# A change to a kernel

A Trainium2 kernel in raw Bass. Each change is traced through the code before it is run; then its result is given, and at the end why.

## The inputs

From the reference program:

~~~python
kernel_name = 'mk_gnn_resnorm_d4_gnn_r32_1283e8'
~~~

The reference program's inputs, by name, type and shape:

~~~text
x: float32 [50000, 128]
src: int32 [25000]
dst: int32 [25000]
edge_attr_16: float32 [25000, 16]
edge_type_8: int32 [25000]
edge_weight: float32 [25000]
edge_weight1: float32 [25000, 1]
L0_gnn_Wl0: float32 [128, 128]
L0_gnn_bl0: float32 [128]
L0_gnn_Wr0: float32 [128, 128]
L0_gnn_Wl1: float32 [128, 128]
L0_gnn_bl1: float32 [128]
L0_gnn_Wr1: float32 [128, 128]
L0_gnn_Wl2: float32 [128, 128]
L0_gnn_bl2: float32 [128]
L0_gnn_Wr2: float32 [128, 128]
L1_gnn_bond_W: float32 [16, 128]
L1_gnn_bond_b: float32 [128]
L1_gnn_eps: float32 [1]
L1_gnn_W1: float32 [128, 256]
L1_gnn_b1: float32 [256]
L1_gnn_W2: float32 [256, 128]
L1_gnn_b2: float32 [128]
L2_gnn_t: float32 [128]
L2_gnn_W1: float32 [128, 128]
L2_gnn_b1: float32 [128]
L2_gnn_g1: float32 [128]
L2_gnn_be1: float32 [128]
L2_gnn_W2: float32 [128, 128]
L2_gnn_b2: float32 [128]
L2_gnn_g2: float32 [128]
L2_gnn_be2: float32 [128]
L2_gnn_Wt: float32 [128, 128]
L2_gnn_bt: float32 [128]
L3_gnn_W1: float32 [8, 128, 128]
L3_gnn_loop_w1: float32 [128, 128]
L3_gnn_b1: float32 [128]
L3_gnn_W2: float32 [8, 128, 128]
L3_gnn_loop_w2: float32 [128, 128]
L3_gnn_b2: float32 [128]
~~~

## The kernel

This version passes the check below. Parts that the changes do not touch are left out, as marked.

~~~python
from contextlib import ExitStack
import concourse.bass as bass
from concourse import mybir
F32 = mybir.dt.float32
F16 = mybir.dt.float16
I32 = mybir.dt.int32
U16 = mybir.dt.uint16
ALU = mybir.AluOpType
ACT = mybir.ActivationFunctionType
AX = mybir.AxisListType
P = 128
N, E, D = 50000, 25000, 128
TILES = -(-E // P)
LAST = E - (TILES - 1) * P
BATCH = 7
BATCHES = TILES // BATCH
RING = 4
HALF = 512
PAIR = 2 * HALF
ROWS = HALF // P
LW = 2
WORD = 1 << 16
NPAIR = -(-N // PAIR)
NHALF = 2 * NPAIR
BLOCKS = PAIR // P
TOP = N - PAIR
EVERY = 3
GROUP = 2
MORE = 2
AHEAD = RING - 1
REL = 8
LATER = 2
DE = 16
HT = TILES // 2
# ... lines 35 to 40 stand in the diff
    def __init__(self, kind, layer, source, out, res=None, relu=False, norm=False):
        self.kind, self.layer, self.source, self.out = kind, layer, source, out
        self.res, self.relu, self.norm = res, relu, norm
class Counted:
    def __init__(self, semaphore, base):
        self.semaphore, self.base = semaphore, base
class StepSemaphores:
    PAIRS = ("loaded", "put", "feature_stored", "residual", "scaled_stored", "dinv_loaded")
# ... lines 49 to 55 stand in the diff
            totals[name] += total * used
            return at
        def pair(name, total, used=True):
            return [one(f"{name}{a}", total, used) for a in range(2)]
        rows, last, gin, gcn, two = part == 0, part >= 2, part == 3, part >= 4, part == 5
        self.loaded, self.stored = pair("loaded", 16 * NPAIR), pair("put", 16 * NPAIR)
        self.batch_in = one("taken", 0 if rel else BATCHES + gin)
        self.hi_done = one("high", (1 + rel) * BATCHES)
        self.lo_done = one("low", (1 + rel) * BATCHES)
        self.every_ready = one("every", NHALF)
        self.out_done = one("out", NHALF)
        self.feature_done = one("feature", NHALF)
        self.rows_done = one("rows", NHALF)
        self.rows_copied = one("rows_copied", NHALF)
        self.turned = one("turned", NHALF, rows or two)
        self.turn_copied = one("turn_copied", NHALF, rows or two)
        self.agg_done = one("agg", NHALF, rows and not rel)
        self.feature_stored = pair("feature_stored", 16 * NPAIR, not last or two)
        self.scaled_stored = pair("scaled_stored", 16 * NPAIR, gin)
        self.scaled = one("scaled", NPAIR, gin or part == 4)
        self.dinv_loaded = pair("dinv_loaded", 16 * NPAIR, gcn)
        self.gain_step, self.gained = one("gain_step", NPAIR, gcn), one("gained", NPAIR, gcn)
        self.bn2, self.var2, self.std2 = one("bn2", NPAIR, two), one("var2", NPAIR, two), one("std2", NPAIR, two)
        self.rstd2, self.moved2, self.normed2 = one("rstd2", NPAIR, two), one("moved2", NPAIR, two), one("normed2", NPAIR, two)
        self.sum_made = one("sum_made", NHALF, two)
        self.hidden_made = one("hidden_made", 2 * NHALF, gin)
        self.hidden_done = one("hidden_done", 2 * NHALF, gin)
        self.emb_done = one("emb_done", 2 * BATCHES + 2, gin)
        self.emb_used = one("emb_used", 2 * BATCHES + 4, gin)
        self.gelu_done = one("gelu_done", BATCHES + 1, gin)
# ... lines 86 to 91 stand in the diff
        self.moved = one("moved", NPAIR, last)
        self.normed = one("normed", NPAIR, last)
        self.copied = one("copied", BATCHES + 1, rel)
        self.et_done = one("turned_edges", 2 * (BATCHES + 2), rel)
        self.masked_done = one("masked_done", REL * (2 * BATCHES + 1), rel)
        self.masked_used = one("masked_used", REL * (2 * BATCHES + 1), rel)
class RoundSemaphores:
    def __init__(self, weights_in, weights_before, oh_ready, oh_used):
        self.weights_in, self.weights_before = weights_in, weights_before
        self.oh_ready, self.oh_used = oh_ready, oh_used
ROUNDS = [
    Round(SAGE, 0, "x", "s1", relu=True),
    Round(SAGE, 1, "s1", "s2", relu=True),
    Round(SAGE, 2, "s2", "x1", res="x", norm=True),
    Round(GIN, 0, "x1", "x2", res="x1", norm=True),
    Round(GCN, 1, "s1", "s2", relu=True, norm=True),
    Round(GCN, 2, "s2", "x3", res="x2", relu=True, norm=True),
    Round(RGCN, 1, "x3", "s1", relu=True),
    Round(RGCN, 2, "s1", "out", res="x3", norm=True),
]
NROUNDS = len(ROUNDS)
def part_of(rd):
    return {(SAGE, 0): 0, (SAGE, 1): 1, (SAGE, 2): 2, (RGCN, 1): 1, (RGCN, 2): 2, (GIN, 0): 3, (GCN, 1): 4, (GCN, 2): 5}[rd.kind, rd.layer]
def build_gnn(nc, A, out_ap, rounds=ROUNDS):
    ctx = ExitStack()
    with ctx:
        def sb(name, shape, dt=F32):
            return ctx.enter_context(nc.sbuf_tensor(name, shape, dt))
        def ps(name, shape):
            return ctx.enter_context(nc.psum_tensor(name, shape, F32))
        def sem(name):
            return ctx.enter_context(nc.semaphore(name))
        def flat(ap):
            return ap.rearrange("p a d -> p (a d)")
        dram = {"x": A["x"], "out": out_ap}
        feature = [nc.dram_tensor(f"feature{k}", (NHALF, P, HALF), F32, kind="Internal").ap() for k in range(2)]
        list2_dram = nc.dram_tensor("list2_scratch", (NHALF + 1, LW), U16, kind="Internal").ap()
        for name in ("s1", "s2", "x1", "x2", "x3"):
            dram[name] = nc.dram_tensor(f"node_{name}", (N, D), F32, kind="Internal").ap()
        type_dram = nc.dram_tensor("type_scratch", (BATCHES, BATCH * P), F16, kind="Internal").ap()
        dinv_dram = nc.dram_tensor("dinv_scratch", (NHALF, HALF), F32, kind="Internal").ap()
        raw = sb("raw", [P, RING * BATCH, D])
        msg = sb("msg", [P, TILES, 2 * D], F16)
        edge_v = sb("edge_v", [P, BATCH, D])
        attr_now = sb("attr_now", [P, P])
        src_i = sb("src_i", [P, TILES], I32)
        dst_f = sb("dst_f", [P, TILES])
        ew = sb("ew", [P, TILES])
        ew1 = sb("ew1", [P, TILES])
        type_in = sb("type_in", [P, RING, BATCH * P], F16)
        ecol = sb("ecol", [P, TILES, 4], F16)
        onehot = sb("onehot", [P, 2 * EVERY + MORE * GROUP, HALF], F16)
        h_in = sb("h_in", [P, BLOCKS, D])
        h_t = sb("h_t", [P, 2, HALF])
        agg_t = sb("agg_t", [P, 2, HALF])
        res_in = sb("res_in", [P, BLOCKS, D])
        u = sb("u", [P, BLOCKS, D])
        v_ring = sb("v_ring", [P, 2 * BLOCKS, D])
        v, o2 = v_ring[:, 0:BLOCKS, :], v_ring[:, BLOCKS:2 * BLOCKS, :]
        o = sb("o", [P, BLOCKS, D])
        hid = sb("hid", [P, 2, 2, HALF])
        more_masked = sb("more_masked", [P, REL - 4, HALF])
        masked = [hid[:, k // 2, k % 2, :] for k in range(4)] + [more_masked[:, k, :] for k in range(REL - 4)]
        total = hid[:, 0, :, :].rearrange("p q (k d) -> p (q k) d", d=D)
        stats = [sb(f"stats{n}", [P, BLOCKS, 6]) for n in range(2)]
# ... lines 157 to 162 stand in the diff
        inv_e = sb("inv_e", [P, TILES])
        sage_bias = sb("sage_bias", [P, 3])
        dinv = sb("dinv", [P, NHALF * 4])
        w = sb("w", [P, REL + 1, D])
        bond = sb("bond", [P, BATCH, D])
        bias = sb("bias", [P, D])
        gain = sb("gain", [P, D])
        shift = sb("shift", [P, D])
        b1_col = sb("b1_col", [P, 2])
        one_eps = sb("one_eps", [P, 1])
        t_col = sb("t_col", [P, 1])
        t_rep = sb("t_rep", [P, P])
        bt = sb("bt", [P, D])
        col_i = h_t[:, 0, :].bitcast(I32)
        lane_i = agg_t[:, 0, 0:2 * P].bitcast(I32)
        odd_i = agg_t[:, 1, 0:2 * NPAIR + 2].bitcast(I32)
        row_i = sb("row_i", [P, 1], I32)
        base_i = sb("base_i", [P, NHALF], I32)
        colf = sb("colf", [P, P])
        rowf = sb("rowf", [P, 1])
        iota = sb("iota", [P, HALF], F16)
        basef = sb("basef", [P, NHALF])
        negbase = sb("negbase", [P, NHALF])
        ident = sb("ident", [P, P])
        ones = sb("ones", [P, P])
        lists2 = sb("lists2", [1, (NHALF + 1) * LW], U16)
        words = lists2[:, :].bitcast(I32)
        dst_i = flat(res_in[:, 0:2, :])[:, 0:TILES].bitcast(I32)
        etype_f = flat(o[:, 2:4, :])[:, 0:TILES]
        etype_i = flat(res_in[:, 2:4, :])[:, 0:TILES].bitcast(I32)
        dst_rows = res_in[0:HT, 4:6, :].bitcast(I32)
        before, diag = (edge_v[:, k, :] for k in range(2))
        touch = edge_v[0:HT, 3:7, 0:NHALF]
        list2_f = sb("list2_f", [NHALF + 1, LW])
        list2_rows = sb("list2_rows", [NHALF + 1, LW], U16)
        whole = sb("whole", [NHALF, 1], I32)
        tile_no, odd_f = flat(v[:, 2:4, :])[:, 0:TILES], flat(v[:, 4:6, :])[:, 0:2 * NPAIR + 2]
        chosen, mirror = t_rep[0:NHALF, 0:NHALF + 1], bt[:, :]
        RUN = 2 * P
        tiles_dst = flat(v[0:HT, 0:2, :])
        same, run = hid[0:HT, 0, 0, 0:RUN], hid[0:HT, 0, 0, RUN:2 * RUN]
        tiles_back, same_back = hid[0:HT, 0, 1, 0:RUN], hid[0:HT, 0, 1, RUN:2 * RUN]
        run_back, run_ones = hid[0:HT, 1, 0, 0:RUN], hid[0:HT, 1, 0, RUN:2 * RUN]
        ends = hid[0:HT, 1, 1, 0:4 * HT]
        earlier_m, later_m = (more_masked[0:HT, k, 0:2 * TILES].rearrange("p (q t) -> p q t", q=2) for k in range(2))
        run_wide = more_masked[0:HT, 2, :].rearrange("p (k e) -> p k e", e=P)
        equal = more_masked[0:HT, 3, 0:TILES]
        back_sb = more_masked[:, 3, TILES:2 * TILES]
        at_first, at_last = flat(o2[:, 0:2, :])[:, 0:TILES], flat(o2[:, 2:4, :])[:, 0:TILES]
# ... lines 212 to 297 left out
        def is_last(it):
            return isinstance(it, int) and it == NPAIR - 1
        def exists(it):
            return not isinstance(it, int) or 0 <= it < NPAIR
# ... lines 302 to 320 left out
        def wait_apart(eng, semaphore, value):
            if isinstance(semaphore, Counted):
                semaphore, value = semaphore.semaphore, value + semaphore.base
            eng.wait_ge(semaphore, value)
            eng.sem_inc(passed, 1)
# ... lines 326 to 328 left out
        def half_of(it, a):
            return (0 if isinstance(it, int) and it == NPAIR - 1 else it * (-PAIR) + TOP) + a * HALF
# ... lines 331 to 340 left out
        def wait(eng, counted, value):
            if not isinstance(value, int) or value > 0:
                eng.wait_ge(counted.semaphore, value + counted.base)
        def run_steps(eng, step, end=NPAIR - 1, begin=2, extra=1):
# ... lines 345 to 348 left out
            for it in range(end, NPAIR + extra):
                step(it)
        def all_stored(eng, r):
            for counted_ in S[r].stored + (S[r].scaled_stored if rounds[r].kind == GIN else []) + (
                    S[r].feature_stored if part_of(rounds[r]) == 5 else []):
                wait(eng, counted_, 16 * NPAIR)
        def pair_list(eng, kind, row):
            first, second, third = packed(words[0:1, bass.ds(row, 3)], kind)
            i1 = group_of(eng, second)
            return ((tile_in(eng, first), group_of(eng, first), i1),
                    (tile_in(eng, second), i1, group_of(eng, third), tile_in(eng, third))), (first, second, third)
        def later_list(eng, kind, row):
            items, (first, second, third) = pair_list(eng, kind, row)
            return (batch_in_word(eng, second), batch_in_word(eng, first), batch_in_word(eng, third)), items
        def odd_list(eng, kind, row):
            items, (first, second, third) = pair_list(eng, kind, row)
            return (batch_in_word(eng, second), batch_in_word(eng, first)), items
        def single_list(eng, kind, row):
            first, second = packed(words[0:1, bass.ds(row, 2)], kind)
            return tile_in(eng, first), group_of(eng, first), group_of(eng, second)
# ... lines 369 to 380 left out
        def _(sp):
# ... lines 382 to 397 left out
            def sage(r, rd, k):
# ... lines 399 to 416 left out
                def residual(it, a):
                    if not exists(it):
                        return
                    wait(sp, q.sum_made if k == 5 else q.rows_copied, it * 2 + (a - 1))
                    sp.dma_start(half_buf(res_in, a), half_rows(res_rows, it, a)).then_inc(q.res_loaded[a].semaphore, 16)
                def store_scaled(it):
                    if not exists(it):
                        return
                    for a in range(2):
                        if isinstance(it, int) and it == NPAIR - 1:
# ... lines 427 to 434 left out
                def next_weights():
# ... lines 436 to 438 left out
                    if k == 4:
                        wait(sp, q.gained, NPAIR)
# ... lines 441 to 447 left out
                def store_table(it, a):
                    if not exists(it):
                        return
                    if isinstance(it, int) and it == NPAIR - 1 and a == 0:
                        next_weights()
                    if isinstance(it, int) and it == NPAIR - 1:
# ... lines 454 to 457 left out
                def store_rows(it):
                    if not exists(it):
                        return
                    if isinstance(it, int) and it == NPAIR - 1:
                        next_weights()
                    for a in range(2):
                        if isinstance(it, int) and it == NPAIR - 1:
                            wait(sp, q.stored[a], 16 * it)
                    wait(sp, q.scaled if k == 4 else q.normed2 if k == 5 else q.normed, it + 1)
# ... lines 467 to 517 left out
                run_steps(sp, step, NPAIR - 2, begin=4 if k >= 4 else 2, extra=4 if k == 5 else 3 if k == 4 else 1)
                if k == 3:
                    store_scaled(NPAIR - 1)
                if k < 2:
                    for a in range(2):
                        wait(sp, q.feature_stored[a], 16 * NPAIR)
# ... lines 524 to 535 left out
        def _(pool):
            nc.gpsimd.iota(col_i[:, :], pattern=[[1, ROWS], [ROWS, P]], base=0, channel_multiplier=0).then_inc(iotas, 1)
            nc.gpsimd.iota(lane_i[:, :], pattern=[[1, 2 * P]], base=0, channel_multiplier=0).then_inc(iotas, 1)
            nc.gpsimd.iota(odd_i[:, :], pattern=[[2, NPAIR + 1], [4, 2]], base=-1, channel_multiplier=0).then_inc(iotas, 1)
            nc.gpsimd.iota(row_i[:, :], pattern=[[0, 1]], base=0, channel_multiplier=1).then_inc(iotas, 1)
            nc.gpsimd.iota(base_i[:, :], pattern=[[-PAIR, NPAIR], [HALF, 2]], base=TOP,
# ... lines 542 to 628 left out
        def _(act):
# ... lines 630 to 632 left out
            def sage(r, k, rel):
# ... lines 634 to 703 left out
                def deviation(it):
                    if exists(it):
                        wait(act, q.var_done, it + 1)
                        nc.scalar.activation(std[0][:, :], mv[0][:, :, 1:2].rearrange("p b o -> p (b o)"), ACT.Sqrt,
                                             bias=eps_col[:, 0:1]).then_inc(q.std_done.semaphore, 1)
                def normalise(it, halves=(0, 1)):
                    if not exists(it):
                        return
                    if halves[0] == 0:
                        wait(act, q.moved, it + 1)
# ... lines 714 to 718 left out
                    for b in range(ROWS * halves[0], ROWS * (halves[-1] + 1)):
                        last = nc.scalar.activation(o[:, b, :], tile_ap(v_ring, (it % 2) * BLOCKS + b), ACT.Identity,
                                                    bias=nmr[0][:, b:b + 1], scale=rstd[0][:, b:b + 1])
                    if halves[-1] == 1:
                        last.then_inc(q.normed.semaphore, 1)
                def relu_out(it, a):
                    if exists(it):
                        wait_apart(act, q.rows_done, it * 2 + (a + 1))
                        nc.scalar.activation(flat(v_ring[:, bass.ds((it % 2) * BLOCKS + 4 * a, 4), :]), p_dense[:, a, :], ACT.Relu
                                             ).then_inc(q.rows_copied.semaphore, 1)
                def normalise_rows(it):
                    if not exists(it):
                        return
                    wait(act, q.moved, it + 1)
                    wait(act, q.gained, it)
                    act.sem_inc(passed, 1)
                    for b in range(BLOCKS):
                        last = nc.scalar.activation(u[:, b, :], tile_ap(v_ring, (it % 2) * BLOCKS + b), ACT.Identity,
                                                    bias=nmr[0][:, b:b + 1], scale=rstd[0][:, b:b + 1])
                    last.then_inc(q.normed.semaphore, 1)
                def scale_rows(it):
                    if not exists(it):
                        return
                    wait(act, q.gained, it + 1)
# ... lines 743 to 745 left out
                    for b in range(BLOCKS):
                        last = nc.scalar.activation(o[:, b, :], res_in[:, b, :], ACT.Copy,
                                                    scale=dinv[:, bass.ds(it * BLOCKS + b, 1)])
                    last.then_inc(q.scaled.semaphore, 1)
                def second_deviation(it):
                    if exists(it):
                        wait(act, q.var2, it + 1)
                        nc.scalar.activation(std[1][:, :], mv[1][:, :, 1:2].rearrange("p b o -> p (b o)"), ACT.Sqrt,
                                             bias=eps_col[:, 0:1]).then_inc(q.std2.semaphore, 1)
                def rows_turned(it, a):
                    if exists(it):
                        wait(act, q.turned, it * 2 + (a + 1))
                        wait(act, q.feature_stored[a], it * 16)
                        nc.scalar.activation(turned_rows[a], p_tr[:, :], ACT.Copy).then_inc(q.turn_copied.semaphore, 1)
                def second_normalise(it):
                    if not exists(it):
                        return
                    wait(act, q.moved2, it + 1)
                    wait(act, q.turned, it * 2)
                    for a in range(2):
                        wait(act, q.stored[a], it * 16)
                    for b in range(BLOCKS):
                        last = nc.scalar.activation(o[:, b, :], total[:, b, :], ACT.Identity,
                                                    bias=nmr[1][:, b:b + 1], scale=rstd[1][:, b:b + 1])
                    last.then_inc(q.normed2.semaphore, 1)
                def step(it):
                    batches(it)
                    if k == 4:
                        relu_out(it - 1, 1)
                        scale_rows(it - 3)
                        deviation(it - 1)
                        relu_out(it, 0)
                        normalise_rows(it - 1)
                        return
                    if k == 5:
                        relu_out(it - 1, 1)
                        second_normalise(it - 3)
                        rows_turned(it - 4, 1)
                        deviation(it - 1)
                        relu_out(it, 0)
                        rows_turned(it - 3, 0)
                        normalise_rows(it - 1)
                        second_deviation(it - 2)
                        return
                    if k == 0:
                        turn_copy(it, 1)
                        feature_out(it, 0)
                        table_out(it - 1, 1)
                        turn_copy(it + 1, 0)
                        feature_out(it, 1)
                        table_out(it, 0)
                    elif k == 1:
                        feature_out(it, 1)
                        table_out(it, 0)
                        feature_out(it + 1, 0)
                        table_out(it, 1)
# ... lines 802 to 808 stand in the diff
                        normalise(it - 1, (1,))
                    else:
                        feature_out(it, 1)
                        deviation(it - 1)
                        feature_out(it + 1, 0)
                        normalise(it - 1)
                if k == 3:
                    gelu(0)
                early_batches(act, PT, batch)
                if k == 0:
                    turn_copy(0, 0)
                elif k == 3:
                    sums_out(0, 0)
                elif k < 3:
                    feature_out(0, 0)
                run_steps(act, step, begin=4 if k >= 4 else 2, extra=4 if k == 5 else 3 if k == 4 else 1)
            for r, rd in enumerate(rounds):
                s = R[r]
                if rd.kind == SAGE:
                    sage(r, rd.layer, False)
                    if rd.layer == 2:
                        act.wait_ge(deg_ready, 1)
                        nc.scalar.activation(dinv[:, :], dinv[:, :], ACT.Sqrt).then_inc(deg_root, 1)
                    continue
                act.wait_ge(s.weights_in, weights_of[r] + s.weights_before)
                sage(r, part_of(rd), rd.kind == RGCN)
        @block.tensor
        def _(pe):
            PT = mybir.EngineType.PE
            pe.wait_ge(prep_to_pe, 1)
            for q in range(4):
                last = nc.tensor.transpose(p_tr[0:NHALF, q * NHALF:(q + 1) * NHALF],
                                           touch[0:HT, q, :], ident[0:HT, 0:HT])
            last.then_inc(pe_prep, 1)
            pe.wait_ge(prep_to_pe, 2)
            nc.tensor.matmul(p_edge[0:NHALF + 1, 0:1], before[0:NHALF, 0:NHALF + 1], n_items[0:NHALF, 0:1],
                             start=True, stop=True)
            nc.tensor.matmul(p_wide[0:NHALF, 0, 0:NHALF], ones[0:NHALF, 0:NHALF], diag[0:NHALF, 0:NHALF],
                             start=True, stop=True).then_inc(pe_prep, 1)
            pe.wait_ge(prep_to_pe, 3)
            nc.tensor.matmul(p_dense[0:NHALF + 1, 0, 0:1], chosen, n_batches[0:NHALF, 0:1],
                             start=True, stop=True).then_inc(pe_prep, 1)
            pe.wait_ge(prep_to_pe, 4)
            for q in range(2):
                nc.tensor.transpose(p_tr[0:HT, q * P:(q + 1) * P], etype_f[:, q * HT:(q + 1) * HT], ident[:, :])
            for q in range(2):
                nc.tensor.matmul(p_dense[0:HT, 1, q * P:(q + 1) * P], dst_f[:, q * HT:(q + 1) * HT], mirror,
                                 start=q == 0, stop=True, skip_group_check=True)
            nc.tensor.matmul(p_wide[:, 0, 0:4 * HT], ones[0:HT, :], ends, start=True, stop=True).then_inc(pe_prep, 1)
# ... lines 858 to 872 left out
            def sage(r, k, rel):
# ... lines 874 to 1005 left out
                def residual_sum(it, a):
                    if not exists(it):
                        return
                    wait(pe, q.gained, it)
                    nc.tensor.matmul(p_wide[:, a, :], ones_half, shift_parts, start=True, stop=True, skip_group_check=True)
                    wait(pe, q.res_loaded[a], it * 16 + 16)
                    nc.tensor.matmul(p_wide[:, a, :], ident[:, :], half_buf(res_in, a), start=False, stop=True,
                                     skip_group_check=True).then_inc(q.sum_made.semaphore, 1)
                def turn_rows(it, a):
                    if not exists(it):
                        return
                    wait(pe, q.normed2, it + 1)
# ... lines 1018 to 1113 left out
        def _(dve):
# ... lines 1115 to 1127 left out
            V.memset(eps_col[:, :], EPS)
# ... lines 1129 to 1136 left out
            for a in range(2):
                link(V.memset(basef[:, NHALF - 2 + a:NHALF - 1 + a], float(a * HALF)))
# ... lines 1139 to 1141 left out
            V.tensor_scalar(mirror, colf[:, :], rowf[:, 0:1], float(P - 1), ALU.add, ALU.is_equal)
# ... lines 1143 to 1148 left out
            V.tensor_scalar(col[0][:, :], rowf[:, :], float(LAST), None, ALU.is_lt)
            link(V.tensor_scalar(last_tile, last_tile, 1.0, None, ALU.add))
            link(V.tensor_tensor(last_tile, last_tile, col[0][:, :], ALU.mult))
            link(V.tensor_scalar(last_tile, last_tile, -1.0, None, ALU.add))
# ... lines 1153 to 1162 left out
            link(V.tensor_tensor(low, low, rows, ALU.add))
# ... lines 1164 to 1166 left out
            for q in range(2):
                V.tensor_scalar(col[q][0:HT, :], rowf[0:HT, :], -1.0, float(2 * P - q * HT), ALU.mult, ALU.add)
                V.tensor_scalar(col[2 + q][0:HT, :], rowf[0:HT, :], float(1 + q * HT), None, ALU.add)
                V.tensor_scalar(high, basef[0:HT, :], t_max[:, q:q + 1], None, ALU.is_le)
                link(V.tensor_scalar(both, basef[0:HT, :], float(HALF - 1), t_min[:, q:q + 1], ALU.add, ALU.is_ge))
# ... lines 1172 to 1181 left out
            link(V.tensor_scalar(first, near, -1.0, float(2 * P), ALU.mult, ALU.add))
            link(V.tensor_tensor(first, first, some, ALU.mult))
            link(V.tensor_scalar(first, first, float(TILES - EVERY), None, ALU.min))
            link(V.tensor_scalar(last1, first, float(EVERY), None, ALU.add))
            link(V.tensor_tensor(last1, last1, far, ALU.max))
            link(V.scalar_tensor_tensor(out=some, in0=last1, scalar=float(-EVERY), in1=first,
                                        op0=ALU.add, op1=ALU.subtract))
            link(V.tensor_scalar(o[g, 1, 0:GROUPS], colf[g, 0:GROUPS], float(GROUP), some, ALU.mult, ALU.is_lt))
            link(V.tensor_reduce(n_items[g, :], o[g, 1, 0:GROUPS], AX.X, ALU.add))
            link(V.tensor_scalar(some, n_items[g, :], float(-GROUP), float(TILES - EVERY), ALU.mult, ALU.add))
            link(V.tensor_tensor(first, first, some, ALU.min))
            link(V.tensor_scalar(last1, n_items[g, :], float(GROUP), float(EVERY), ALU.mult, ALU.add))
            link(V.tensor_tensor(last1, last1, first, ALU.add))
# ... lines 1195 to 1199 left out
            link(V.scalar_tensor_tensor(out=seen, in0=seen, scalar=-0.5 * AHEAD * BATCH, in1=p_wide[g, 0, g],
                                        op0=ALU.mult, op1=ALU.add))
            link(V.tensor_reduce(needed, seen, AX.X, ALU.max))
            link(V.tensor_scalar(o[g, 1, 0:BATCHES], colf[g, 0:BATCHES], float(BATCH), needed, ALU.mult, ALU.is_lt))
            link(V.tensor_reduce(n_batches[g, :], o[g, 1, 0:BATCHES], AX.X, ALU.add))
            link(V.tensor_scalar(some, rowf[g, :], 1.0 / 3.0, 0.5 - LATER, ALU.mult, ALU.add))
            link(V.tensor_scalar(some, some, float(BATCHES), None, ALU.min))
            link(V.tensor_tensor(n_batches[g, :], n_batches[g, :], some, ALU.max))
            link(V.tensor_scalar(far, rowf[g, :], float(NHALF - 1), float(BATCHES), ALU.is_equal, ALU.mult))
# ... lines 1209 to 1215 left out
            link(V.tensor_tensor(list2_f[g, 1:2], list2_f[g, 1:2], first, ALU.add))
# ... lines 1217 to 1220 left out
            for q in range(2):
                V.tensor_scalar(tile_col[q], rowf[0:HT, :], float(q * HT), None, ALU.add)
# ... lines 1223 to 1225 left out
            def runs(out, flags, source):
                V.memset(flags, 0.0)
                link(V.tensor_copy(out, run_ones))
                for q in range(2):
                    last = V.tensor_tensor(flags[:, q * P + 1:(q + 1) * P], source[:, q * P + 1:(q + 1) * P],
                                           source[:, q * P:(q + 1) * P - 1], ALU.is_equal)
                link(last)
                link(V.tensor_tensor_scan(out, flags, run_ones, 0.0, ALU.mult, ALU.add))
# ... lines 1234 to 1255 left out
            link(V.tensor_tensor(at_first, at_first, at_last, ALU.add))
            dve.wait_ge(pe_prep, 6)
            link(V.tensor_tensor(at_first, at_first, in_tile, ALU.add))
            link(V.tensor_scalar(at_first, at_first, -1.0, 1.0, ALU.add, ALU.max))
            V.reciprocal(inv_e[:, :], at_first).then_inc(inv_ready, 1)
            dve.wait_ge(types_stored, 16)
            dve.wait_ge(lists_in, 16)
            def sage_round(r, k, rel):
                q, rounds_s = S[r], R[r]
                def embedded_sum(e):
                    wait_apart(dve, q.batch_in, e + 1)
                    for part, (j0, j1) in enumerate(QUARTERS):
                        wait_apart(dve, q.emb_done, 2 * e + (part + 1))
                        V.tensor_tensor(
                            edge_v[:, j0:j1, :], raw[:, bass.ds((e % RING) * BATCH + j0, j1 - j0), :],
                            embedded[part][:, 0:(j1 - j0) * D].rearrange("p (j d) -> p j d", d=D), ALU.add
                            ).then_inc(q.emb_used.semaphore, 1)
                def masks(e, part):
# ... lines 1274 to 1276 left out
                    for m in range(REL):
                        wait(dve, q.masked_used, e * (2 * REL) + (part * REL + m + 1))
                        V.scalar_tensor_tensor(
                            out=masked[m][:, cols],
                            in0=flat(type_in[:, bass.ds(e % RING, 1), j0 * P:j1 * P]), scalar=float(m),
# ... lines 1282 to 1349 left out
                def onehots(it, these):
                    if not rel:
                        first_onehots(it, 0, these[0])
                    more_onehots(it, 0, these)
                def batches_ahead(these):
                    if these:
                        each_batch(dve, *these, batch)
                def sums(it, a):
                    if k or rel or not exists(it):
                        return
                    wait(dve, q.turned, it * 2 + (a + 1))
                    wait(dve, q.out_done, it * 2 + (a - 1))
                    V.tensor_copy(agg_t[:, a, :], p_agg[:, a, :]).then_inc(q.agg_done.semaphore, 1)
                def degrees(it, a):
                    if k != 2 or rel or not exists(it):
                        return
                    wait_apart(dve, q.out_done, it * 2 + (a + 1))
                    V.tensor_reduce(deg[:, bass.ds(it * BLOCKS + 4 * a, 4)],
                                    p_dense[:, a, 0:16].rearrange("p (b c) -> p b c", c=4)[:, :, 0:3], AX.X, ALU.add)
                def add(it, a):
                    if k < 2 or not exists(it):
                        return
                    wait(dve, q.rows_done, it * 2 + (a + 1))
                    wait(dve, q.res_loaded[a], it * 16 + 16)
                    if a == 0:
                        wait(dve, q.normed, it - 1)
                    V.tensor_tensor(v_ring[:, bass.ds((it % 2) * BLOCKS + 4 * a, 4), :],
                                    (p_dense if rel or k == 3 else p_wide)[:, a, :].rearrange("p (b d) -> p b d", d=D),
                                    res_in[:, 4 * a:4 * a + 4, :], ALU.add).then_inc(q.rows_copied.semaphore, 1)
                def statistics(it, a):
                    if k < 2 or not exists(it):
                        return
                    wait_apart(dve, q.rows_copied, it * 2 + (a + 1))
                    for b in range(4 * a, 4 * a + 4):
                        last = V.bn_stats(stats[0][:, b, :], tile_ap(v_ring, (it % 2) * BLOCKS + b))
                    last.then_inc(q.bn_done.semaphore, 1)
                    if a == 1:
                        wait_apart(dve, q.bn_done, it * 2 + 2)
                        for b in range(BLOCKS):
                            last = V.bn_aggr(mv[0][:, b, :], stats[0][:, b, :])
                        last.then_inc(q.var_done.semaphore, 1)
                def scale_and_move(it):
                    if k < 2 or not exists(it):
                        return
                    wait(dve, q.std_done, it + 1)
                    wait(dve, q.normed, it)
                    V.reciprocal(rstd[0][:, :], std[0][:, :]).then_inc(q.rstd_done.semaphore, 1)
                    wait(dve, q.rstd_done, it + 1)
# ... lines 1398 to 1403 stand in the diff
                    wait(dve, q.out_done, it * 2 + (a + 1))
                    wait(dve, q.dinv_loaded[a], it * 16 + 16)
                    wait(dve, q.rows_done, it * 2 + (a - 1))
                    V.tensor_tensor(agg_t[:, a, :], p_agg[:, a, :], dinv_row[:, a, :], ALU.mult
                                    ).then_inc(q.feature_done.semaphore, 1)
                def wide(row):
                    return row[:, :].unsqueeze(1).to_broadcast([P, BLOCKS, D])
                def gain_pass(it):
                    if not exists(it):
                        return
                    wait(dve, q.normed, it + 1)
                    V.tensor_tensor(u[:, :, :], u[:, :, :], wide(gain), ALU.mult).then_inc(q.gain_step.semaphore, 1)
                def shift(it):
                    if exists(it):
                        wait(dve, q.gain_step, it + 1)
                        wait(dve, q.scaled, it)
                        V.tensor_tensor(res_in[:, :, :], u[:, :, :], wide(bt), ALU.add).then_inc(q.gained.semaphore, 1)
                        return
                def total_and_statistics(it):
                    if not exists(it):
                        return
                    wait(dve, q.gain_step, it + 1)
                    wait(dve, q.sum_made, it * 2 + 2)
                    wait(dve, q.normed2, it)
                    V.tensor_tensor(total[:, :, :], u[:, :, :], p_wide[:, :, :].rearrange("p a (b d) -> p (a b) d", d=D),
                                    ALU.add).then_inc(q.gained.semaphore, 1)
                    wait_apart(dve, q.gained, it + 1)
                    for b in range(BLOCKS):
                        last = V.bn_stats(stats[1][:, b, :], total[:, b, :])
                    last.then_inc(q.bn2.semaphore, 1)
                    wait_apart(dve, q.bn2, it + 1)
                    for b in range(BLOCKS):
                        last = V.bn_aggr(mv[1][:, b, :], stats[1][:, b, :])
                    last.then_inc(q.var2.semaphore, 1)
                def second_scale_and_move(it):
                    if not exists(it):
                        return
                    wait(dve, q.std2, it + 1)
                    wait(dve, q.normed2, it)
                    V.reciprocal(rstd[1][:, :], std[1][:, :]).then_inc(q.rstd2.semaphore, 1)
                    wait(dve, q.rstd2, it + 1)
                    V.scalar_tensor_tensor(out=nmr[1][:, :], in0=mv[1][:, :, 0:1].rearrange("p b o -> p (b o)"),
                                           scalar=-1.0, in1=rstd[1][:, :], op0=ALU.mult, op1=ALU.mult
                                           ).then_inc(q.moved2.semaphore, 1)
                def first_gcn_step(it):
                    now, after, ahead = next_items(it)
                    if now:
                        onehots(it + 1, now)
                    scaled_sums(it, 1)
                    statistics(it - 1, 0)
                    statistics(it - 1, 1)
                    gain_pass(it - 2)
                    if now:
                        first_onehots(it + 1, 1, after)
                    scale_and_move(it - 1)
                    shift(it - 2)
                    scaled_sums(it + 1, 0)
                    batches_ahead(ahead)
                def second_gcn_step(it):
                    now, after, ahead = next_items(it)
                    if now:
                        onehots(it + 1, now)
                    scaled_sums(it, 1)
                    statistics(it - 1, 0)
                    statistics(it - 1, 1)
                    scale_and_move(it - 1)
                    if now:
                        first_onehots(it + 1, 1, after)
                    total_and_statistics(it - 2)
                    scaled_sums(it + 1, 0)
                    second_scale_and_move(it - 2)
                    gain_pass(it - 1)
                    batches_ahead(ahead)
                def scale_rows(it):
                    if not exists(it):
                        return
                    wait(dve, q.normed, it + 1)
                    for a in range(2):
                        wait(dve, q.scaled_stored[a], it * 16)
                    V.tensor_tensor(u[:, :, :], o[:, :, :],
                                    dinv[:, bass.ds(it * BLOCKS, BLOCKS)].unsqueeze(2).to_broadcast([P, BLOCKS, D]),
                                    ALU.mult).then_inc(q.scaled.semaphore, 1)
                def gin_step(it):
                    now, after, ahead = next_items(it)
                    if now:
# ... lines 1489 to 1498 stand in the diff
                    now, after, ahead = next_items(it)
                    degrees(it, 0)
                    if now:
                        onehots(it + 1, now)
                    statistics(it - 1, 0)
                    add(it - 1, 1)
                    statistics(it - 1, 1)
                    degrees(it, 1)
                    if now:
                        first_onehots(it + 1, 1, after)
                    scale_and_move(it - 1)
                    add(it, 0)
                    batches_ahead(ahead)
                def step(it):
                    if k == 2 and not rel:
                        mean_step(it)
                        return
                    if k == 3:
                        gin_step(it)
                        return
                    if k == 4:
                        first_gcn_step(it)
                        return
                    if k == 5:
                        second_gcn_step(it)
                        return
                    now, after, ahead = next_items(it)
                    sums(it, 0)
                    degrees(it, 0)
                    if now:
                        onehots(it + 1, now)
                    scale_and_move(it - 1)
                    add(it, 0)
                    statistics(it, 0)
                    sums(it, 1)
                    degrees(it, 1)
                    if now:
                        first_onehots(it + 1, 1, after)
                    add(it, 1)
                    statistics(it, 1)
                    batches_ahead(ahead)
                if r:
                    wait(dve, S[r - 1].out_done, NHALF)
                now, after = pair_list(dve, PT, 0)[0]
                first_onehots(0, 0, now[0])
                first_onehots(0, 1, after[0])
                if k == 3:
                    embedded_sum(0)
# ... lines 1547 to 1553 left out
                if k == 3:
                    scale_rows(NPAIR - 1)
            def exact_parts(row, parts):
# ... lines 1557 to 1562 left out
                for m in (1, 2):
                    link(V.scalar_tensor_tensor(out=part_rest, in0=part_half[m], scalar=ident[0:3, m:m + 1],
                                                in1=part_rest, op0=ALU.mult, op1=ALU.add))
                for b in range(ROWS):
                    link(V.tensor_copy(parts[:, b * D:(b + 1) * D], part_rest))
            def round_constants(k):
                V.memset(ones_half, 1.0)
                exact_parts(bias, bias_parts)
                if k == 3:
                    link(V.tensor_scalar(one_eps[:, :], one_eps[:, :], 1.0, None, ALU.add))
# ... lines 1573 to 1580 left out
                else:
                    V.tensor_scalar(t_rep[:, :], ones[:, :], t_col[:, 0:1], None, ALU.mult).then_inc(const_pe, 1)
                    dve.wait_ge(const_used, 1)
                    link(V.tensor_tensor(bt[:, :], bt[:, :], p_wide[:, 0, 0:D], ALU.add))
                    link(V.tensor_scalar(bt[:, :], bt[:, :], 0.0, None, ALU.max))
                    link(V.tensor_tensor(bt[:, :], bt[:, :], shift[:, :], ALU.add))
                V.drain().then_inc(constants, 1)
            for r, rd in enumerate(rounds):
                s = R[r]
                if rd.kind == SAGE:
# ... lines 1591 to 1593 left out
                    link(V.tensor_scalar(deg[:, :], deg[:, :], 2.0, None, ALU.add))
                    V.tensor_scalar(dinv[:, :], deg[:, :], 1e-30, None, ALU.max).then_inc(deg_ready, 1)
                    dve.wait_ge(deg_root, 1)
                    link(V.reciprocal(dinv[:, :], dinv[:, :]))
# ... lines 1598 to 1639 left out
~~~

## The check

Each version is built for the chip and then run in the instruction-level simulator with its race detector on. The run must end, and the outputs must be finite and agree with the reference within bounds. A version can fail by a data race, a semaphore race, a deadlock, NaN or inf, wrong values, a read of memory that it has not written, or a refusal by the build. The simulator fills memory that was never written with NaN and refuses most reads of bytes that still belong to an earlier tile.

## Change 1, to the kernel above

~~~diff
--- before.py
+++ after.py
@@ -35,6 +35,8 @@
 GROUPS = -(-TILES // GROUP)
 TURNS = BATCHES // RING
 EPS = 1e-5
+HALF_BITS = float(0x1fbd1df5)
+ROOT_STEPS = 8
 assert TILES % BATCH == 0 and BATCHES % RING == 0 and TILES % 2 == 0
 SAGE, GIN, GCN, RGCN = "sage", "gin", "gcn", "rgcn"
 class Round:
@@ -49,7 +51,7 @@
     NAMES = ("taken", "high", "low", "every", "out", "feature", "rows", "rows_copied", "turned", "turn_copied", "agg",
              "bn", "var", "std", "rstd", "moved", "normed", "copied", "turned_edges", "masked_done", "masked_used",
              "hidden_made", "hidden_done", "scaled", "emb_done", "emb_used", "gelu_done", "weighed_edges",
-             "gain_step", "gained", "bn2", "var2", "std2", "rstd2", "moved2", "normed2", "sum_made")
+             "gain_step", "gained", "root", "bn2", "var2", "std2", "rstd2", "moved2", "normed2", "sum_made")
     def __init__(self, shared, totals, part, rel):
         def one(name, total, used=True):
             at = Counted(shared[name], totals[name])
@@ -86,6 +88,7 @@
         self.weighed = one("weighed_edges", BATCHES + 1, gin)
         self.res_loaded = pair("residual", 16 * NPAIR, last and part != 4)
         self.bn_done = one("bn", NHALF, last)
+        self.root = one("root", ROOT_STEPS * NPAIR, gin)
         self.var_done = one("var", NPAIR, last)
         self.std_done = one("std", NPAIR, last)
         self.rstd_done = one("rstd", NPAIR, last)
@@ -157,6 +160,7 @@
         mv = [sb(f"mv{n}", [P, BLOCKS, 2]) for n in range(2)]
         std = [sb(f"std{n}", [P, BLOCKS]) for n in range(2)]
         eps_col = sb("eps_col", [P, 1])
+        root_r = sb("root_r", [P, BLOCKS])
         rstd = [sb(f"rstd{n}", [P, BLOCKS]) for n in range(2)]
         nmr = [sb(f"nmr{n}", [P, BLOCKS]) for n in range(2)]
         deg = sb("deg", [P, NHALF * 4])
@@ -802,7 +806,6 @@
                     elif k == 3:
                         sums_out(it, 1)
                         hidden(it, 0)
-                        deviation(it - 1)
                         sums_out(it + 1, 0)
                         normalise(it - 1, (0,))
                         hidden(it, 1)
@@ -1398,6 +1401,42 @@
                     V.scalar_tensor_tensor(out=nmr[0][:, :], in0=mv[0][:, :, 0:1].rearrange("p b o -> p (b o)"),
                                            scalar=-1.0, in1=rstd[0][:, :], op0=ALU.mult, op1=ALU.mult
                                            ).then_inc(q.moved.semaphore, 1)
+                x16, guess, second = std[0], std[1], rstd[1]
+                quotient, inverse = nmr[1], root_r
+                def root_variance(it):
+                    if exists(it):
+                        wait_apart(dve, q.var_done, it + 1)
+                        V.tensor_scalar(x16[:, :], mv[0][:, :, 1:2].rearrange("p b o -> p (b o)"), EPS, 1.0 / 16.0,
+                                        ALU.add, ALU.mult).then_inc(q.root.semaphore, 1)
+                def root_guess(it):
+                    if exists(it):
+                        wait_apart(dve, q.root, it * ROOT_STEPS + 1)
+                        V.tensor_scalar(guess[:, :].bitcast(I32), x16[:, :].bitcast(I32), 0.5, HALF_BITS,
+                                        ALU.mult, ALU.add).then_inc(q.root.semaphore, 1)
+                def root_inverse(it, m):
+                    if exists(it):
+                        wait_apart(dve, q.root, it * ROOT_STEPS + m)
+                        V.reciprocal(inverse[:, :], (guess if m == 2 else second)[:, :]).then_inc(q.root.semaphore, 1)
+                def root_quotient(it, m):
+                    if exists(it):
+                        wait_apart(dve, q.root, it * ROOT_STEPS + m)
+                        V.scalar_tensor_tensor(out=quotient[:, :], in0=x16[:, :], scalar=1.0 if m == 3 else 4.0,
+                                               in1=inverse[:, :], op0=ALU.mult, op1=ALU.mult
+                                               ).then_inc(q.root.semaphore, 1)
+                def root_sum(it, m):
+                    if exists(it):
+                        wait_apart(dve, q.root, it * ROOT_STEPS + m)
+                        V.tensor_tensor((second if m == 4 else guess)[:, :], quotient[:, :],
+                                        (guess if m == 4 else second)[:, :], ALU.add).then_inc(q.root.semaphore, 1)
+                def inverse_and_move(it):
+                    if exists(it):
+                        wait(dve, q.normed, it)
+                        wait_apart(dve, q.root, it * ROOT_STEPS + 8)
+                        V.reciprocal(rstd[0][:, :], guess[:, :]).then_inc(q.rstd_done.semaphore, 1)
+                        wait(dve, q.rstd_done, it + 1)
+                        V.scalar_tensor_tensor(out=nmr[0][:, :], in0=mv[0][:, :, 0:1].rearrange("p b o -> p (b o)"),
+                                               scalar=-1.0, in1=rstd[0][:, :], op0=ALU.mult, op1=ALU.mult
+                                               ).then_inc(q.moved.semaphore, 1)
                 def scaled_sums(it, a):
                     if not exists(it):
                         return
@@ -1489,10 +1528,18 @@
                         onehots(it + 1, now)
                     add(it - 1, 1)
                     statistics(it - 1, 1)
+                    root_variance(it - 1)
+                    root_guess(it - 1)
                     scale_rows(it - 2)
+                    root_inverse(it - 1, 2)
+                    root_quotient(it - 1, 3)
+                    root_sum(it - 1, 4)
+                    root_inverse(it - 1, 5)
+                    root_quotient(it - 1, 6)
+                    root_sum(it - 1, 7)
                     if now:
                         first_onehots(it + 1, 1, after)
-                    scale_and_move(it - 1)
+                    inverse_and_move(it - 1)
                     add(it, 0)
                     statistics(it, 0)
                 def mean_step(it):
~~~

### Trace

1. The diff, hunk by hunk.
   - Constants `HALF_BITS` and `ROOT_STEPS = 8` are added.
   - `NAMES` gains "root", so one more shared semaphore.
   - `self.root = one("root", ROOT_STEPS * NPAIR, gin)` is added; the neighbouring `std_done` line is context and unchanged.
   - SBUF gains `root_r`, [P, 8] F32.
   - ACT: `deviation(it - 1)` leaves the k == 3 step.
   - DVE: new helpers use `std[0]`, `std[1]`, `rstd[1]`, `nmr[1]`, `root_r`, `mv[0]`, `rstd[0]` and `nmr[0]`, with the semaphores root, var, normed, rstd and moved.
   - `gin_step` calls them, and `inverse_and_move(it - 1)` replaces `scale_and_move(it - 1)`.

2. Sizes. BLOCKS = 1024/128 = 8, so `root_r` is 32 bytes per partition, a small growth. NPAIR = ceil(50000/1024) = 49. "root" reaches 8*49 = 392. The listed names and the six pairs make about fifty shared semaphores, and the Trainium skill gives 256 per NeuronCore (Architecture, The Big Picture). The other semaphores are partly in unprinted lines, but one more is a small addition.

3. Does each wait on root match the count? For it = 0, `root_variance` takes it to 1. `root_guess` waits for 1 and makes 2. `root_inverse(.., 2)` waits for 2 and makes 3. `root_quotient(.., 3)` makes 4, `root_sum(.., 4)` makes 5, inverse 5 makes 6, quotient 6 makes 7, and sum 7 makes 8. `inverse_and_move` waits for 8. For it = 20 the base is 160 and the last wait is 168; for it = 48 they are 384 and 392. All increments come from DVE in a single chain, so no other increment can meet a wait early.

4. Are the values right? x16 = (var + eps)/16. Halving the bit pattern and adding the constant gives a guess g near sqrt(x16). The Trainium skill says the Vector engine converts integers to fp32 and is exact only below 2^24, so some low bits are lost; a first guess that is a few percent off anyway tolerates that. The first pass forms x16/g + g = 2*s1 in `second`. The second pass forms 4*x16/(2*s1) + 2*s1 = 2*x16/s1 + 2*s1 = 4*s2, written to `guess`. Since s2 is near sqrt(x16) = sqrt(var + eps)/4, `guess` is sqrt(var + eps). An error of about 3.5% falls to 6e-4 and then to 2e-7, so the result is sound.

5. Are the scratch buffers safe? `std[1]`, `rstd[1]` and `nmr[1]` are printed in use only by the second normalisation, k == 5, which comes later in `ROUNDS`. `std[0]` was written by ACT in round 2 and read by a DVE reciprocal whose `rstd_done` was waited on. Within a trip, x16 is last read by quotient 6, and root value 7 is waited on before sum 7, so the x16 write for the next trip has a finished reader behind it. `guess`, `second` and `quotient` are each rewritten only after waits on their reader's increment. `root_r` is written by inverse 2 before quotient 3 reads it. All operands are SBUF, so the bitcasts raise no PSUM rule.

6. Does the GIN round itself move without ACT's square root? `normalise(it - 1, (0,))` waits on moved. `inverse_and_move(it - 1)` increments moved after normed >= it - 1, root and rstd waits, none of which needs `std_done`. `nmr[0]` and `rstd[0]` are still guarded by `wait(dve, q.normed, it)`. The round goes on.

7. What went with the removed `deviation` call? It held the wait on `var_done` and the only increment of `q.std_done` in the k == 3 step. The printed ACT code shows no other `deviation` call for k == 3. On the DVE side, the wait for it, in `scale_and_move`, is also gone from `gin_step`. Within the round this balances.

8. Does it balance across rounds? The constructor has `at = Counted(shared[name], totals[name])` and then `totals[name] += total * used`, and `self.std_done = one("std", NPAIR, last)` keeps `last = part >= 2`, which is true for GIN, part 3. Bases for "std": SAGE layer 2 has 0 and leaves total 49. GIN has base 49 and leaves total 98. GCN layer 1 has base 98.
   Real increments: SAGE layer 2 gives 49 through `deviation`. GIN now gives 0. On entry to GCN layer 1 the semaphore holds 49, not 98.

9. Who waits on it there? `first_gcn_step` calls `scale_and_move(it - 1)`, whose first wait is `wait(dve, q.std_done, it + 1)`, and `wait` adds `counted.base`. For pair 0 DVE waits for 98 + 1 = 99. ACT's k == 4 step runs `deviation(0)` once `var_done` is reached, which makes the semaphore 50. It then issues `normalise_rows(0)`, which does `wait(act, q.moved, it + 1)`. Moved for pair 0 comes only after DVE passes 99. ACT can add no further increment, so 50 is the end.

10. Can anything close the gap of 49? The increment is printed as `.then_inc(q.std_done.semaphore, 1)` inside `deviation` alone. Bases are cumulative: `S[r - 1].out_done` is waited through the same base mechanism, and no printed line clears the shared semaphores between rounds. `var_done` stays balanced because `statistics` still runs, and rstd, moved and normed are still incremented 49 times in GIN. Only std is short.

11. Weighing. The arithmetic, the root chain and the reuse of buffers hold. The first fault met is in the round after GIN: DVE waits for std at 99 while ACT stops at 50 awaiting moved. That holds on every schedule, and no race found earlier would come before it. The forecast is a deadlock in GCN layer 1.

Verdict before the run: it deadlocks (chance of passing: 3 in 100).

### Result

The version deadlocked.

~~~text
DeadlockException: Deadlock detected!
simulate(): machine quiescent with 23 timeline(s) still parked — deadlock:
  Core 0: DVE waits for ACT, ACT waits for DVE.
  The program has branches, so an instruction said to be still to come may never run.
  Core 0: DVE is stuck at I-28972 (Reciprocal, kernel.py:1399): std (Sem140) is 50 and must be >= 99. ACT I-8620 (Activation, kernel.py:711) would add 1, but comes 27 instructions after I-8560, where ACT is stuck; 14 more instructions would add to it.
  Core 0: ACT is stuck at I-8560 (EventSemaphore, just before kernel.py:740): moved (Sem142) is 98 and must be >= 99. DVE I-28974 (TensorScalarPtr, kernel.py:1401) would add 1, but comes 1 instruction after I-28972, where DVE is stuck; 13 more instructions would add to it.
  Core 0: PL is stuck at I-4179 (RegisterMove, just before kernel.py:551): low (Sem129) is 113 and must be >= 114. DVE I-28997 (Ten
~~~

## Trying a fix

Steps 7 to 10 found this fault. DVE is stuck on std, 50 against 99, and ACT on moved, 98 against 99. Change 1 removed GIN's increments but left its 49 counted. The total must omit GIN, which corrects every later base at once.

~~~diff
--- before.py
+++ after.py
@@ -91,5 +91,5 @@
         self.root = one("root", ROOT_STEPS * NPAIR, gin)
         self.var_done = one("var", NPAIR, last)
-        self.std_done = one("std", NPAIR, last)
+        self.std_done = one("std", NPAIR, last and not gin)
         self.rstd_done = one("rstd", NPAIR, last)
         self.moved = one("moved", NPAIR, last)
~~~

GIN now adds 0 to the std total, so GCN layer 1 has base 49 and its first wait is for 50, the value ACT reaches; later rounds follow alike. No GIN code waits on std. The patch adds no memory or semaphore. What remains is a fault hidden later, such as reuse of `std[0]`, which ACT writes again only after `var_done`, or a value outside the bounds. Both look unlikely. Chance of passing: 91 in 100.

The patched version passed the check.

The pass confirms that the std ranges agree with the increments and that no second fault was hidden behind them. It does not confirm the chip, where the patched version was not run. The patch cures the fault: GIN stops reserving what it no longer increments. It gives up no part of the change and adds no wait.

## Why change 1 failed

The rule comes from the code: `one` reserves a range of a shared semaphore with `totals[name] += total * used`, and `wait` adds `counted.base`. A round that reserves 49 must therefore increment 49 times if a later round is to wait on the same semaphore. Before the change, `deviation(it - 1)` in the k == 3 step of ACT supplied GIN's share. A chip would hang too (not run): the Trainium skill's page Debugging Trainium Hangs names unsatisfiable semaphore waits as a cause.

The trace in hindsight. The forecast was right, and by the true cause; steps 8 and 9 decided it, and they hold. Recounted: `NAMES` has 38 entries and the pairs add 12, which is the fifty of step 2. The Newton sums of step 4 do give four times sqrt(x16). Step 10 rested on printed lines only for the absence of a clear, and the message's 50 supports it. The pass of the patched version supports the root arithmetic and the buffer reuse of steps 3 to 6 in the simulator, and shows nothing about the chip.

To carry over. When a change removes the increments of a semaphore whose bases accumulate over rounds, check that the round also stops reserving its share or makes the same number of increments elsewhere. Recount the first wait of the next round that uses it.
